# Rescheduling of the row-maximum, projection and small ring jobs over the steps and places of an attention unit

A Trainium2 kernel in raw Bass, reviewed for correctness before it was run.

## The reference

~~~python
import numpy as np
import jax
import jax.numpy as jnp
def _softmax(x, axis=-1):
    return jax.nn.softmax(x, axis=axis)
def _gelu(x):
    return jax.nn.gelu(x, approximate=True)
def _silu(x):
    return jax.nn.silu(x)
def _sigmoid(x):
    return jax.nn.sigmoid(x)
def _layernorm(x, axis=-1, eps=1e-05):
    m = jnp.mean(x, axis=axis, keepdims=True)
    v = jnp.var(x, axis=axis, keepdims=True)
    return (x - m) / jnp.sqrt(v + eps)
def _scatter_add(tgt, idx, src, axis=0):
    return tgt.at[idx].add(src)
def _segment_sum(src, seg, n):
    return jax.ops.segment_sum(src, seg, n)
kernel_name = 'mk_seq_postln_d1_jaxref_r2_4bfdb3'
def setup_inputs(seed: int=0):
    np.random.seed(seed)
    _w = jnp.asarray
    def _L0_attn_setup():
        import jax, jax.numpy as jnp
        import numpy as np
        NUM_HEADS = 16
        HIDDEN = 512
        HEAD = HIDDEN // NUM_HEADS
        key = jax.random.key(seed)
        k1, k2 = jax.random.split(key)
        embeddings = jax.random.normal(k1, (4, 1024, HIDDEN), dtype=jnp.float32)
        w_qkv = jax.random.normal(k2, (HIDDEN, 3 * HIDDEN), dtype=jnp.float32) * (1.0 / np.sqrt(HIDDEN))
        return {'embeddings': embeddings, 'w_qkv': w_qkv}
    _L0_attn_in = _L0_attn_setup()
    def _L0_ffn_setup():
        import jax, jax.numpy as jnp
        import numpy as np
        BLOCK = 16
        _GRID = jnp.array([0.0, 0.5, 1.0, 1.5, 2.0, 3.0, 4.0, 6.0], dtype=jnp.float32)
        _MID = jnp.array([0.25, 0.75, 1.25, 1.75, 2.5, 3.5, 5.0], dtype=jnp.float32)
        def fp4_quant_dequant(x):
            shape = x.shape
            xb = x.reshape(shape[:-1] + (shape[-1] // BLOCK, BLOCK))
            scale = jnp.max(jnp.abs(xb), axis=-1, keepdims=True) / 6.0
            scale = jnp.maximum(scale, jnp.float32(1e-12))
            xn = xb / scale
            idx = jnp.searchsorted(_MID, jnp.abs(xn))
            q = _GRID[idx] * jnp.sign(xn) * scale
            return q.reshape(shape)
        def fp4_linear(x, w):
            xq = fp4_quant_dequant(x)
            wq = fp4_quant_dequant(w)
            return jnp.einsum('bsk,nk->bsn', xq, wq)
        key = jax.random.key(seed)
        k1, k2, k3, k4 = jax.random.split(key, 4)
        H, I = (512, 1408)
        x = jax.random.normal(k1, (4, 2048, H), dtype=jnp.float32)
        w_gate = jax.random.normal(k2, (I, H), dtype=jnp.float32) * 0.02
        w_up = jax.random.normal(k3, (I, H), dtype=jnp.float32) * 0.02
        w_down = jax.random.normal(k4, (H, I), dtype=jnp.float32) * 0.02
        return {'x': x, 'w_gate': w_gate, 'w_up': w_up, 'w_down': w_down}
    _L0_ffn_in = _L0_ffn_setup()
    _d = {'L0_attn_embeddings': _L0_attn_in['embeddings'], 'L0_attn_w_qkv': _L0_attn_in['w_qkv'], 'L0_ffn_w_gate': _L0_ffn_in['w_gate'], 'L0_ffn_w_up': _L0_ffn_in['w_up'], 'L0_ffn_w_down': _L0_ffn_in['w_down']}
    _x0 = _d['L0_attn_embeddings']
    _d['L0_attn_embeddings'] = jax.random.normal(jax.random.fold_in(jax.random.key(seed), 1), (8, 1024, 512), dtype=_x0.dtype)
    del _x0
    return _d
def reference(L0_attn_embeddings, L0_attn_w_qkv, L0_ffn_w_gate, L0_ffn_w_up, L0_ffn_w_down):
    def _L0_attn_ref(embeddings, w_qkv):
        import jax, jax.numpy as jnp
        import numpy as np
        NUM_HEADS = 16
        HIDDEN = 512
        HEAD = HIDDEN // NUM_HEADS
        b, s, h = embeddings.shape
        result = embeddings @ w_qkv
        result = result.reshape(b, s, 3, NUM_HEADS, HEAD)
        q = jnp.transpose(result[:, :, 0], (0, 2, 1, 3))
        k = jnp.transpose(result[:, :, 1], (0, 2, 1, 3))
        v = jnp.transpose(result[:, :, 2], (0, 2, 1, 3))
        scores = jnp.einsum('bnqd,bnkd->bnqk', q, k) / jnp.sqrt(jnp.float32(h))
        probs = jax.nn.softmax(scores, axis=-1)
        ctx = jnp.einsum('bnqk,bnkd->bnqd', probs, v)
        out = jnp.transpose(ctx, (0, 2, 1, 3)).reshape(b, s, h)
        return out
    def _L0_ffn_ref(x, w_gate, w_up, w_down):
        import jax, jax.numpy as jnp
        import numpy as np
        BLOCK = 16
        _GRID = jnp.array([0.0, 0.5, 1.0, 1.5, 2.0, 3.0, 4.0, 6.0], dtype=jnp.float32)
        _MID = jnp.array([0.25, 0.75, 1.25, 1.75, 2.5, 3.5, 5.0], dtype=jnp.float32)
        def fp4_quant_dequant(x):
            shape = x.shape
            xb = x.reshape(shape[:-1] + (shape[-1] // BLOCK, BLOCK))
            scale = jnp.max(jnp.abs(xb), axis=-1, keepdims=True) / 6.0
            scale = jnp.maximum(scale, jnp.float32(1e-12))
            xn = xb / scale
            idx = jnp.searchsorted(_MID, jnp.abs(xn))
            q = _GRID[idx] * jnp.sign(xn) * scale
            return q.reshape(shape)
        def fp4_linear(x, w):
            xq = fp4_quant_dequant(x)
            wq = fp4_quant_dequant(w)
            return jnp.einsum('bsk,nk->bsn', xq, wq)
        gate = fp4_linear(x, w_gate)
        y = fp4_linear(x, w_up)
        h = jax.nn.silu(gate) * y
        return fp4_linear(h, w_down)
    x = L0_attn_embeddings
    x = _layernorm(x + _L0_attn_ref(x, L0_attn_w_qkv), axis=-1)
    x = _layernorm(x + _L0_ffn_ref(x, L0_ffn_w_gate, L0_ffn_w_up, L0_ffn_w_down), axis=-1)
    return x
_drawn_inputs = setup_inputs
def setup_inputs(seed=0):
    import zlib
    import numpy as np
    out = dict(_drawn_inputs(seed))
    spreads = {}
    factors = {}
    for name, (base, spread) in spreads.items():
        noise = np.random.default_rng([zlib.crc32(name.encode()), seed]).standard_normal(out[name].shape)
        drawn = base * np.exp(spread * noise) if base else spread * noise
        out[name] = jnp.asarray(drawn.astype(out[name].dtype))
    for name, factor in factors.items():
        out[name] = (out[name] * factor).astype(out[name].dtype)
    return out
~~~

## The kernel before

This version passed the check below.

Parts that the change does not touch are left out, as marked.

~~~python
import concourse.bass as bass
from concourse import mybir
from collections import deque
from contextlib import ExitStack
F32 = mybir.dt.float32
BF16 = mybir.dt.bfloat16
F16 = mybir.dt.float16
U16 = mybir.dt.uint16
U32 = mybir.dt.uint32
ALU = mybir.AluOpType
ACT = mybir.ActivationFunctionType
AX_X = mybir.AxisListType.X
B, S, H, I = 8, 1024, 512, 1408
HEADS, HD = 16, 32
P = 128
TILES = S // P
KH, KI = H // P, I // P
GROUP = P // HD
GROUPS = HEADS // GROUP
UNITS = 2 * GROUPS
UNIT_TILES = TILES // 2
BATCHES = 4
STEPS = UNITS * TILES
BUFS = 3
RING, RING_FFN = 4, 2
SLOTS = 3
BANK = 512
HALVES = S // BANK
SCALE = 1.0 / float(H) ** 0.5
EPS = 1e-5
BLK = 16
HI, LO = 0, 1
PRODUCTS = ((HI, HI), (HI, LO), (LO, HI))
Q_STACK, K_STACK = (HI, HI, LO), (HI, LO, HI)
STACK = len(Q_STACK) * HD
STACK_M = STACK + 2
STACK_DMAS = len(Q_STACK) * GROUP
STACKS = ("k", "q0", "q1")
MAX_JOBS = 2 * TILES * HALVES
TILE_K = BANK // P
QK_PARTS = ((1, 0), (1, 1), (0, 0), (0, 1))
QK_JOBS = len(QK_PARTS)
STACK_JOBS = {"k": 2, "q0": 3, "q1": 4}
PROJ_JOBS = 6
CHUNKS = ((0, 512), (512, 512), (1024, I - 1024))
H_PIECES = (slice(0, I // 2), slice(I // 2, I))
ROUND = 1.5 * 2.0 ** 22
GAIN_X = 256.0
GAIN_W = 2.0 ** 13
BELOW = 1.0 - 2.0 ** -23
def projection(g, jobs=range(PROJ_JOBS)):
    return [q for j in jobs for q in quarters(g, j)]
def maxima_of(p):
    return [("max", p, n) for n in range(MAX_JOBS)] + [("neg", p, 0)]
QUARTERS = 4
POOL_SUMS = [TILES - 2] * (UNITS - 1) + [TILES // 2]
MAX_STEPS = (5, 5, 5, 5, 5, 4, 3, 0)
MAX_STEPS_LAST = (5, 5, 5, 5, 5, 4, 1, 2)
MADE = (((1, (4, 5)), (1, 1, 1, 1, 1, 1, 1, 1)), ((2, (0, 1)), (1, 1, 1, 1, 1, 1, 1, 1)),
        ((2, (2, 3, 4)), (2, 2, 2, 1, 1, 1, 2, 1)), ((2, (5,)), (3, (0, 1)), (2, 1, 1, 2, 1, 2, 2, 1)),
        ((3, (2, 3, 4)), (2, 2, 2, 1, 1, 1, 2, 1)), ((3, (5,)), (4, (0,)), (4, 0, 0, 0, 0, 1, 1, 2)),
        ((4, (1, 2, 3)), (0, 2, 2, 2, 2, 2, 2, 0)), ((4, (4,)), (1, 1, 1, 1, 0, 0, 0, 0)))
SCORES_AT, VALUES_AT = (0, 1, 3, 4), 2
SUM_STEP, SUM_T_STEP, CTX_STEP = 2, 3, 4
ADD_TILE, ADD_TILE_LAST = 4, 3
LN_MOMENTS, LN_SCALE = 5, 6
X_TURNS = [(UNITS - 3, t) for t in range(1, TILES)] + [(UNITS - 2, 0)]
def pool_sums(u):
    return POOL_SUMS[u % UNITS]
PER_BATCH = {"xT": TILES, "xhT": TILES, "hT": TILES, "max": UNITS, "neg": UNITS, "sum": UNITS, "sumT": UNITS, "ctx": UNITS}
def of_batch(b, places):
    return tuple([(kind, a + b * PER_BATCH.get(kind, GROUPS), j) for kind, a, j in place] for place in places)
def quarters(g, j):
    return [(f"proj{n}", g, j) for n in range(QUARTERS)]
def unit_projections(u):
    *made, by_step = MADE[u]
    return [q for g, jobs in made for j in jobs for q in quarters(g, j)], by_step
def unit_jobs(u, t):
    b, u = divmod(u, UNITS)
    ends = u == UNITS - 1
    counts = MAX_STEPS_LAST if ends else MAX_STEPS
    m = [("max", u + 1, n) for n in range(sum(counts[:t]), sum(counts[:t + 1]))]
    made, by_step = unit_projections(u)
    q = made[sum(by_step[:t]):sum(by_step[:t + 1])]
    other = []
    if u > 0:
        other += [("sumT", u - 1, 0)] if t == SUM_T_STEP else []
        other += [("ctx", u - 1, 0)] if t == CTX_STEP else []
    if (u, t) in X_TURNS:
        other += [("xT", X_TURNS.index((u, t)), 0)]
    total = [("sum", u - 1, 0)] if u > 0 and t == SUM_STEP else []
    neg = [("neg", u + 1, 0)] if t == TILES - 1 and not ends else []
    if t == 0:
        return of_batch(b, (m[0:1] + q[0:1] + m[1:2], m[2:3], [], m[3:4] + q[1:2], other, m[4:5] + q[2:] + m[5:]))
    return of_batch(b, ([], m[0:1] + q[0:1], m[1:2] + total, neg + m[2:3] + other, m[3:4] + q[1:2], m[4:5] + q[2:] + m[5:]))
def first_jobs(b):
    v = quarters(GROUPS, PROJ_JOBS - 1)
    return of_batch(b, (v[0:2], [("sum", UNITS - 1, 0), ("xhT", 0, 0), ("neg", UNITS, 0)] + v[2:]
                        + [("sumT", UNITS - 1, 0)], [("ctx", UNITS - 1, 0)]))
def tile_jobs(i):
    b, i = divmod(i, TILES)
    if i == 0:
        return of_batch(b, ([("xhT", 1, 0)], [], [], []))
    turns = [("hT", i - 1, n) for n in range(len(CHUNKS))]
    if i == TILES - 1:
        return of_batch(b, (turns[0:1], turns[1:2], turns[2:], [("hT", i, 0)]))
    return of_batch(b, (turns[0:1], turns[1:2], [("xhT", i + 1, 0)] + turns[2:], []))
def tail_jobs(b):
    qk = [quarters(GROUPS + 1, j) for j in range(QK_JOBS)]
    return of_batch(b, (qk[0], [("hT", TILES - 1, 1)], [("hT", TILES - 1, 2)], qk[1] + qk[2] + qk[3]))
def ffn_jobs(b):
    jobs = []
    for i in range(TILES * b, TILES * (b + 1)):
        for part in tile_jobs(i):
            jobs += part
    return jobs + [job for part in tail_jobs(b) for job in part]
def vector_steps(steps):
    late = []
    for u, t in steps:
        order = []
        for place in unit_jobs(u, t):
            for kind, a, j in place:
                if kind == "xT" or (kind == "proj3" and j < QK_JOBS):
                    late.append((kind, a, j))
                elif kind in ("max", "neg", "sumT", "ctx"):
                    order.append((kind, a, j))
                    if kind == "max":
                        order += late
                        late = []
        if t == TILES - 1:
            order += late
            late = []
        yield order
class Ring:
    def __init__(self, batches, slots, ffn_slots, first_qk, first_v, first_unit):
        self.number, self.slot, self.before = {}, {}, {}
        self.first_qk, self.first_v, self.first_unit = first_qk, first_v, first_unit
        turn, held, last_in, self.last_in = deque(range(slots)), None, {}, []
        for b, (jobs, ffn) in enumerate(batches):
            if b > 0:
                turn.appendleft(slots - 1)
                turn.append(ffn_slots)
                last_in[slots - 1], last_in[ffn_slots] = ("gate", b - 1, 0), ("y", b - 1, 0)
            for n, (kind, a, j) in enumerate(jobs + ffn):
                if n == len(jobs):
                    turn = deque(slot for slot in turn if slot < ffn_slots)
                    self.last_in.append(dict(last_in))
                if kind in ("proj1", "proj2"):
                    continue
                if kind == "proj3":
                    self.number["proj", a, j] = len(self.number)
                    turn.append(held)
                    continue
                job = ("proj" if kind == "proj0" else kind, a, j)
                slot = turn.popleft()
                self.slot[job], self.before[job] = slot, last_in.get(slot)
                last_in[slot] = job
                if kind == "proj0":
                    held = slot
                else:
                    self.number[job] = len(self.number)
                    turn.append(slot)
    def full(self, job):
        return self.number[job] + 1
    def qk(self, g):
        return g - self.first_qk
    def group(self, g):
        return g - self.first_v
    def unit(self, u):
        return u - self.first_unit
def post_ln_block(nc, x_in, w_qkv, w_gate, w_up, w_down, out):
    ctx = ExitStack()
    with ctx:
        def sb(name, shape, dt):
            return ctx.enter_context(nc.sbuf_tensor(name, shape, dt))
        def pb(name, shape, dt):
            return ctx.enter_context(nc.psum_tensor(name, shape, dt))
        sems = []
        def sem(name):
            s = ctx.enter_context(nc.semaphore(name))
            sems.append(s)
            return s
        wqkv = sb("wqkv", [P, 2, KH, 3 * H], BF16)
        wgu = sb("wgu", [P, 2 * KH, 2 * I], F16)
        wd = sb("wd", [P, 2 * KI, H], BF16)
        x = sb("x", [P, TILES, H], F32)
        qs_even = sb("qs_even", [P, HALVES, GROUP, BANK], BF16)
        ks_even = sb("ks_even", [P, GROUP, S], BF16)
        v_even = sb("v_even", [P, TILES, GROUP, HD], F32)
        ones = sb("ones", [P, HD], F32)
        split = sb("split", [P, 2, 2, S], BF16)
        spill = sb("spill", [P, 2, BANK], F32)
        xT = sb("xT", [P, 2, KH, S], BF16)
        x1 = sb("x1", [P, 4, H], F32)
        identf = sb("identf", [P, P], F32)
        ctx_new = sb("ctx_new", [P, UNIT_TILES, P], F32)
        rec = sb("rec", [P, UNIT_TILES, GROUP], F32)
        mx = sb("mx", [P, MAX_JOBS], F32)
        neg = sb("neg", [P, 2 * TILES], F32)
        negT = sb("negT", [2 * TILES, 2, P], BF16)
        shift = sb("shift", [P, 4], F32)
        stats = sb("stats", [P, 6], F32)
        mv = sb("mv", [P, 4, 2], F32)
        var_eps = sb("var_eps", [P, 4], F32)
        rstd = sb("rstd", [P, 4], F32)
        minus_half = sb("minus_half", [P, 1], F32)
        amax = sb("amax", [P, I // BLK], F32)
        inv = sb("inv", [P, I // BLK], F32)
        sc_h = sb("sc_h", [P, I // BLK], F32)
        sc_x = sb("sc_x", [P, H // BLK], F32)
        gain = sb("gain", [P, 6], F32)
        w_max, w_all, w_pow, w_inv, w_gain, un_gain = (gain[:, i:i + 1] for i in range(6))
        WORDS = 10240
        arena = sb("arena", [P, WORDS], F32)
        def carve(at, n, dt):
            words = n if dt == F32 else n // 2
            ap = arena[:, at:at + words]
            return (ap if dt == F32 else ap.bitcast(dt)), at + words
        at = 0
        qs_odd, at = carve(at, GROUP * S, BF16)
        ks_odd, at = carve(at, GROUP * S, BF16)
        v_odd, at = carve(at, TILES * GROUP * HD, F32)
        pr_f, probs_end = carve(at, (BUFS - 1) * GROUP * BANK, F32)
        assert probs_end <= WORDS
        qs = [qs_even, qs_odd.rearrange("p (a h n) -> p a h n", a=HALVES, h=GROUP)]
        ks = [ks_even, ks_odd.rearrange("p (h n) -> p h n", h=GROUP)]
        v = [v_even, v_odd.rearrange("p (t h d) -> p t h d", t=TILES, h=GROUP)]
        wd_f = wd[:, :, :].rearrange("p k n -> p (k n)").bitcast(F32)
        WIDE = GROUP * BANK
        p_wd, acc_f, ctxT, sumT = (wd_f[:, a:b] for a, b in (
            (0, WIDE), (WIDE, 2 * WIDE), (2 * WIDE, 2 * WIDE + BANK), (2 * WIDE + BANK, 2 * WIDE + 2 * BANK)))
        probs_f = [p_wd] + [pr_f[:, n * WIDE:(n + 1) * WIDE] for n in range(BUFS - 1)]
        probs = [f.rearrange("p (h n) -> p h n", h=GROUP) for f in probs_f]
        acc_odd = acc_f.rearrange("p (h n) -> p h n", h=GROUP)
        acc = [(x1[:, 2:4, :], spill[:, :, :]), (acc_odd[:, 0:2, :], acc_odd[:, 2:4, :])]
        at = 0
        r_h, at = carve(at, I, BF16)
        q_h, at = carve(at, I, F32)
        h, at = carve(at, I, F32)
        hp_f, at = carve(at, 2 * I, BF16)
        hT_f, at = carve(at, 2 * I, BF16)
        spare, at = carve(at, 2 * 2 * H, F32)
        pw_w, at = carve(at, 2 * H, BF16)
        at = max(at, probs_end)
        sg_f, at = carve(at, 2 * BANK, F32)
        assert at <= WORDS
        spill_f = spill[:, :, :].rearrange("p b n -> p (b n)").bitcast(BF16)
        pw, r_x = spill_f[:, 0:I], spill_f[:, I:I + H]
        split_f = split[:, :, :, :].rearrange("p w a n -> p (w a n)").bitcast(F32)
        xn, q_x = split_f[:, 0:H], split_f[:, H:2 * H]
        xhT = [split_f[:, n * H:(n + 1) * H].bitcast(F16).rearrange("p (i n) -> p i n", n=P) for n in (2, 3)]
        hT = [f.rearrange("p (i n) -> p i n", n=P) for f in (hp_f, hT_f)]
        sg = sg_f.rearrange("p (b n) -> p b n", b=2)
        x1_f = x1[:, :, :].rearrange("p b n -> p (b n)")
        raw = [x1_f[:, 0:2 * H], x1_f[:, 2 * H:4 * H], spare[:, 0:2 * H], spare[:, 2 * H:4 * H]]
        x_f = x[:, :, :].rearrange("p t n -> p (t n)")
        raw_qkv = [x_f[:, 0:3 * H], x_f[:, 3 * H:2 * 3 * H]]
        amax_gu = sg_f[:, 0:2 * KI * H // BLK]
        w_q = [q_h, hT_f.bitcast(F32)]
        w_sc = [sc_h, ctx_new[:, :, :].rearrange("p t c -> p (t c)")]
        inv_gu = spill[:, :, :].rearrange("p b n -> p (b n)")[:, 0:2 * KI * H // BLK]
        wd_kept = nc.dram_tensor("wd_kept", [P, 2 * KI, H], BF16, kind="Internal").ap()
        SC = [pb(f"SC{n}", [P, BANK], F32) for n in range(SLOTS)]
        CT = pb("CT", [P, BANK], F32)
        R = [pb(f"R{i}", [P, BANK], F32) for i in range(RING)]
        GU = [(SC[0][:, :], SC[1][:, :]), (SC[2][:, :], R[RING - 1][:, :])]
        Y = [CT[:, :], R[RING_FFN][:, :]]
        def kept(t):
            return x[:, t, :]
        def staged(t):
            return x1[:, t % 2, :]
        def pieces(i):
            b, i = divmod(i, TILES)
            cols = [chunk_cols(c) for c in range(len(CHUNKS))] if in_chunks(i) else H_PIECES
            extra = len(CHUNKS) - len(H_PIECES)
            before = (len(H_PIECES) * TILES + 2 * extra) * b + len(H_PIECES) * i + (extra if i > 0 else 0)
            return [(before + n, c) for n, c in enumerate(cols)]
        def pieces_before(i, col):
            return pieces(i)[0][0] + sum(c.start < col for _, c in pieces(i))
        def in_chunks(i):
            return i % TILES in (0, TILES - 1)
        def rounds_before(i):
            b, i = divmod(i, TILES)
            return (TILES + 2 * (len(CHUNKS) - 1)) * b + i + (len(CHUNKS) - 1 if i > 0 else 0)
        def chunk_cols(c):
            return slice(CHUNKS[c][0], CHUNKS[c][0] + CHUNKS[c][1])
        def chunk_tiles(c):
            return CHUNKS[c][1] // P
        def ring_of(ring, job):
            return R[ring.slot[job]]
        def ring_tiles(ring, job, n):
            return R[ring.slot[job]][:, 0:n * P].rearrange("p (i c) -> p i c", c=P)
        def ring_16(ring, job, n, dt=BF16):
            return R[ring.slot[job]][:, :].bitcast(dt)[:, 0:n * P].rearrange("p (i c) -> p i c", c=P)
        ring_full = sem("ring_full")
# ... lines 296 to 445 left out
        def vector_ring(dve, link, ring, x_of):
# ... lines 447 to 457 left out
            def maximum(p, j):
# ... lines 459 to 461 left out
                if j == MAX_JOBS - 1:
                    dve.wait_ge(max_done, MAX_JOBS * (pi + 1))
                    nc.vector.tensor_reduce(neg[:, :], mx[:, :].rearrange("p (m k) -> p m k", k=HALVES),
                                            AX_X, ALU.max, negate=True).then_inc(neg_done, 1)
                    dve.wait_ge(neg_done, pi + 1)
            def maxima_transposed(p):
                job, pi = ("neg", p, 0), ring.unit(p)
                dve.wait_ge(ring_full, ring.full(job))
                if pi >= 1:
# ... lines 471 to 475 left out
        def tensor_ring(pe, ring, x_of):
            def released(kind, a, j):
# ... lines 478 to 483 left out
                elif kind == "max":
                    pe.wait_ge(max_done, MAX_JOBS * ring.unit(a) + j + 1)
                elif kind == "neg":
                    pe.wait_ge(negT_done, ring.unit(a) + 1)
                elif kind == "ctx":
# ... lines 489 to 506 left out
            def do(job):
# ... lines 508 to 540 left out
                elif kind == "max":
# ... lines 542 to 545 left out
                    last = nc.tensor.matmul(ring_of(ring, job)[:, :], qs[g % 2][0:STACK, a % 2, hl, t * P:(t + 1) * P],
                                            ks[g % 2][0:STACK, hl, half * BANK:(half + 1) * BANK],
                                            start=True, stop=True)
                elif kind == "neg":
                    pe.wait_ge(neg_done, ring.unit(a) + 1)
                    last = nc.tensor.transpose(ring_of(ring, job)[0:2 * TILES, 0:P], neg[:, :], identf[:, :])
                elif kind == "sum":
                    pe.wait_ge(pool_sum, sums_done(a, pool_sums(a), 1))
# ... lines 554 to 572 left out
        DOWN_PARTS = (KI // 2 + 1, KI // 2)
        DOWN_ROUNDS = KH * len(DOWN_PARTS)
        ROUNDS = DOWN_ROUNDS + KI
        GU_BLOCKS = 2 * H // BLK
# ... lines 577 to 836 left out
        with nc.Fori(0, B // BATCHES) as n_loop:
            with nc.Block() as block:
# ... lines 839 to 1107 left out
                def _(dve):
# ... lines 1109 to 1138 left out
                    def units(b):
                        last = UNITS * (b + 1) - 1
                        for (u, t), jobs in zip(steps_of(b), vector_steps(steps_of(b))):
# ... lines 1142 to 1144 left out
                            for kind, a, j in jobs:
                                if kind == "proj3":
                                    projected_low(a, j)
                                elif kind == "max":
                                    maximum(a, j)
                                elif kind == "neg":
                                    maxima_transposed(a)
                                elif kind == "sumT":
# ... lines 1153 to 1394 left out
_INS = ['L0_attn_embeddings', 'L0_attn_w_qkv', 'L0_ffn_w_gate', 'L0_ffn_w_up', 'L0_ffn_w_down']
def kernel(**inputs):
# ... lines 1397 to 1402 left out
    for name in _INS:
        a = _np.ascontiguousarray(inputs[name])
        arrays[f"in_{name}_dram"] = a
        args.append(nc.dram_tensor(f"in_{name}_dram", a.shape, _mybir.dt.from_np(a.dtype), kind="ExternalInput").ap())
    args.append(nc.dram_tensor("out_0_dram", (B, S, H), F32, kind="ExternalOutput").ap())
# ... lines 1408 to 1411 left out
~~~

## The change

The change evens out how TensorE's side jobs sit between the score and value matmuls of each attention step. The 32 maxima of the next unit are dealt out as 5, 4, 6, 4, 6, 4 and a tail, instead of five per step. Even steps get their own layout, with one maximum at place 0 and three grouped at place 2. Odd steps start a projection quarter earlier. The set of jobs, and the order within each kind, stay as they were.

~~~diff
--- before.py
+++ after.py
@@ -53,10 +53,10 @@
 def maxima_of(p):
     return [("max", p, n) for n in range(MAX_JOBS)] + [("neg", p, 0)]
 QUARTERS = 4
 POOL_SUMS = [TILES - 2] * (UNITS - 1) + [TILES // 2]
-MAX_STEPS = (5, 5, 5, 5, 5, 4, 3, 0)
-MAX_STEPS_LAST = (5, 5, 5, 5, 5, 4, 1, 2)
+MAX_STEPS = (5, 4, 6, 4, 6, 4, 3, 0)
+MAX_STEPS_LAST = (5, 4, 6, 4, 6, 4, 1, 2)
 MADE = (((1, (4, 5)), (1, 1, 1, 1, 1, 1, 1, 1)), ((2, (0, 1)), (1, 1, 1, 1, 1, 1, 1, 1)),
         ((2, (2, 3, 4)), (2, 2, 2, 1, 1, 1, 2, 1)), ((2, (5,)), (3, (0, 1)), (2, 1, 1, 2, 1, 2, 2, 1)),
         ((3, (2, 3, 4)), (2, 2, 2, 1, 1, 1, 2, 1)), ((3, (5,)), (4, (0,)), (4, 0, 0, 0, 0, 1, 1, 2)),
         ((4, (1, 2, 3)), (0, 2, 2, 2, 2, 2, 2, 0)), ((4, (4,)), (1, 1, 1, 1, 0, 0, 0, 0)))
@@ -90,10 +90,12 @@
         other += [("xT", X_TURNS.index((u, t)), 0)]
     total = [("sum", u - 1, 0)] if u > 0 and t == SUM_STEP else []
     neg = [("neg", u + 1, 0)] if t == TILES - 1 and not ends else []
     if t == 0:
-        return of_batch(b, (m[0:1] + q[0:1] + m[1:2], m[2:3], [], m[3:4] + q[1:2], other, m[4:5] + q[2:] + m[5:]))
-    return of_batch(b, ([], m[0:1] + q[0:1], m[1:2] + total, neg + m[2:3] + other, m[3:4] + q[1:2], m[4:5] + q[2:] + m[5:]))
+        return of_batch(b, (m[0:1] + q[0:1] + m[1:3], m[3:4], [], m[4:5] + q[1:2], other, q[2:]))
+    if t % 2 == 0:
+        return of_batch(b, (m[0:1], [], m[1:4] + total, neg + other + q[0:1], m[4:5] + q[1:2], m[5:6] + q[2:]))
+    return of_batch(b, ([], m[0:1] + q[0:1], m[1:2], neg + q[1:2] + m[2:3] + other, m[3:4], q[2:]))
 def first_jobs(b):
     v = quarters(GROUPS, PROJ_JOBS - 1)
     return of_batch(b, (v[0:2], [("sum", UNITS - 1, 0), ("xhT", 0, 0), ("neg", UNITS, 0)] + v[2:]
                         + [("sumT", UNITS - 1, 0)], [("ctx", UNITS - 1, 0)]))
~~~

## The check

The check is the build for the chip, then a run in the instruction-level simulator with its race detector on. The run must end, and the outputs must be finite and agree with the reference within bounds. The ways it can end:

A. it passes
B. a data race: two accesses to the same memory (SBUF, PSUM or DRAM) that nothing orders, a PSUM bank conflict among them
C. a semaphore race: a wait that different increments can meet, or an increment or clear that is not ordered with a wait and can change what the wait sees
D. deadlock or hang: instructions wait on each other for ever, whether the build finds the cycle, the simulator stops, or the run times out
E. NaN or inf turns up in an output or on the way
F. wrong values: finite, but they differ from the reference by more than the check allows
G. a read of memory that was never written or still holds another tile's data, or an access out of bounds
H. the build refuses the kernel: no space, an operand or instruction that the hardware rules do not allow, or a check of the builder such as low-precision accumulation
I. the chip stops the program with an error

## The review, before the run

**Coverage.** Both tuples must sum to `MAX_JOBS` = 2·8·2 = 32.
- 5+4+6+4+6+4+3+0 = 32 and 5+4+6+4+6+4+1+2 = 32.
- t = 0 has five maxima, and the slices 0:1, 1:3, 3:4, 4:5 take them all.
- Even steps have at most six, and 0:1, 1:4, 4:5, 5:6 take them.
- Odd steps have at most four, and 0:1, 1:2, 2:3, 3:4 take them.
- `q[0:1]`, `q[1:2]`, `q[2:]` appear once and in order in all three returns, including unit 5's four quarters at t = 0.
- `total` is missing from the odd return, but `SUM_STEP` is 2. `sumT` (t = 3) and `ctx` (t = 4) travel in `other`. `neg` (t = 7) is in the odd return.
- Each return still has six places, as `SCORES_AT` and `VALUES_AT` need.

**Order within kinds.** Maxima stay 0..31, so `MAX_JOBS * ring.unit(a) + j + 1` still names the right increment. The reduction at `j == MAX_JOBS - 1` runs in step 6, before `neg` in step 7. In the last unit it runs in step 7, and `neg` follows in `first_jobs`. `mx` and `neg` are reused only after `neg_done` and the transpose, as before.

**PSUM ring.** `Ring` recomputes slots, `before` and numbers from the new order. Each slot therefore still waits for its last occupant, and `ring_full` counts follow. The ring jobs keep to their own four banks. A projection's four quarters hold one bank, and no other job gets it until `proj3`.

**Least trusted: the deferred VectorE work.** `vector_steps` holds `xT` and Q/K `proj3` back until the next `max`, or the end of t = 7. A hang follows if TensorE needs that slot or data at or before that maximum. With no slot held, a released slot returns after three other pops, so three non-maximum pops in between would be fatal. Occurrences in (unit, step) form:
- (1,3) and (3,5): `proj3` at place 1, m1 next.
- (2,1) and (4,1): `proj3` at place 3, m2 next.
- (2,4) and (4,4): `ctx`, `proj3`, then m4.
- (6,2) and (6,4): `proj3` at place 4, m5 next.
- (1,7) and (3,7): only `neg` follows before the end-of-step flush.
- (6,6): `proj3` follows the last maximum. Only `neg` comes before the flush at the end of t = 7.
- (5,1) to (5,5): each `xT` is followed by m3 or m4.
- (5,6) and (5,7): `xT` 5, `neg`, `proj3`, `xT` 6. With one slot held, `xT` 5 takes a, `neg` takes b, `xT` 6 takes c. Slot a returns at the next unit's m0, after the flush.
- (6,0): `xT` 7 now has no maximum behind it in its step. Its flush is m0 of (6,1), and `m[0:1] + q[0:1]` puts that before the projection that needs tiles 4 to 7. The reverse order would have hung.

No case has more than one pop between.

**VectorE order.** At (5,7), `proj3` and `xT` 6 swap. Each kind keeps its own sequence, so counts per kind hold. A semaphore shared between the two kinds would break this, and the bodies are not shown.

**SBUF reuse.** `proj3` for q0 moves from place 4 to 3 at (2,1) and (4,1). The `qs` half it refills was last read by scores two units earlier. K at (1,7) and (3,7) keeps place 1, so the guard it needed before is unchanged. V at (3,2) moves later, and its first use is in unit 4. The first projection over new `xT` tiles at (5,5) follows the flush of `xT` 3 in (5,4).

**Even-step pressure.** Five maxima plus `sum` or `ctx` now precede the score at place 4. VectorE must consume some before it. The old order already needed that: at (1,4), m0, `proj0`, m1, m2 and `ctx` are five pops for four slots.

**Numerics.** Operands and accumulation order are unchanged.

The remaining doubt is hidden ScalarE placement and the unshown VectorE lines at the head of a step.

A 86%, B 3%, C 1%, D 7%, E 0.5%, F 1.5%, G 0.5%, H 0.5%, I 0%.
Forecast: A

## The result

The version passed the check. It also gave the right result on a Trainium2 chip.

## An earlier try

An earlier version of this change deadlocked:

~~~text
DeadlockException: Deadlock detected!
simulate(): machine quiescent with 17 timeline(s) still parked — deadlock:
  core 0 I-14583: parked on SemWait { wait: SyncWait { sync_type: semaphore, id: 116, ant_name: Some("v_done"), wait_mode: sem_ge_imm, wait_value: Some(4), wait_reg: None }, receive_overhead_ns: 12 }
  core 0 I-1594: parked on SemWait { wait: SyncWait { sync_type: semaphore, id: 122, ant_name: Some("negT_done"), wait_mode: sem_ge_imm, wait_value: Some(4), wait_reg: None }, receive_overhead_ns: 0 }
  core 0 I-2764: parked on SemWait { wait: SyncWait { sync_type: semaphore, id: 125, ant_name: Some("exp_done"), wait_mode: sem_ge_imm, wait_value: Some(106), wait_reg: None }, receive_overhead_ns: 8 }
  core 0 I-4845: parked on SemWait { wait: SyncWait { sync_type: semaphore, id: 100, ant_name: Some("ring_full"), wait_mode: sem_ge_imm, wait_value: Some(127), wait_reg: None }, receive_overhead_ns: 8 }
  core 0 I-4847: parked on DeviceAcquire { device: Engine { engine: Activation, component: WAIT_STAGE }, role: OTHER, parts: DeviceParts { mask: 65535, mode: 0 } }
[cut]
~~~

From that version to this one:

~~~diff
--- before.py
+++ after.py
@@ -87,19 +87,19 @@
         other += [("sumT", u - 1, 0)] if t == SUM_T_STEP else []
         other += [("ctx", u - 1, 0)] if t == CTX_STEP else []
     if (u, t) in X_TURNS:
         other += [("xT", X_TURNS.index((u, t)), 0)]
     total = [("sum", u - 1, 0)] if u > 0 and t == SUM_STEP else []
     neg = [("neg", u + 1, 0)] if t == TILES - 1 and not ends else []
     if t == 0:
         return of_batch(b, (m[0:1] + q[0:1] + m[1:3], m[3:4], [], m[4:5] + q[1:2], other, q[2:]))
     if t % 2 == 0:
-        return of_batch(b, (m[0:1], q[0:1], m[1:4] + total, neg + other, m[4:5] + q[1:2], m[5:6] + q[2:]))
+        return of_batch(b, (m[0:1], [], m[1:4] + total, neg + other + q[0:1], m[4:5] + q[1:2], m[5:6] + q[2:]))
     return of_batch(b, ([], m[0:1] + q[0:1], m[1:2], neg + q[1:2] + m[2:3] + other, m[3:4], q[2:]))
 def first_jobs(b):
     v = quarters(GROUPS, PROJ_JOBS - 1)
     return of_batch(b, (v[0:2], [("sum", UNITS - 1, 0), ("xhT", 0, 0), ("neg", UNITS, 0)] + v[2:]
                         + [("sumT", UNITS - 1, 0)], [("ctx", UNITS - 1, 0)]))
 def tile_jobs(i):
     b, i = divmod(i, TILES)
     if i == 0:
         return of_batch(b, ([("xhT", 1, 0)], [], [], []))
~~~

## Which parts matter

Each of these was run through the same check:

- the change without its part at lines 57 to 58 (from `MAX_STEPS = (5, 5, 5, 5, 5, 4, 3, 0)`) of the kernel before: deadlocked ("DeadlockException: Deadlock detected! / simulate(): machine quiescent with 14 timeline(s) still parked — deadlock: /   core 0 I-13841: parked on DeviceAcquire { device: Engine { engine: PE, component: WAIT_STAGE }, role: OTHER, parts: DeviceParts { mask: 65535, mode: 0 } }")
- the change without its part at lines 94 to 95 (from `return of_batch(b, (m[0:1] + q[0:1] + m[1:2], m[2:3], [], m[3:4] + q[1`) of the kernel before: passed the check

## Why

The job lists are one source for several engines. `Ring` and `vector_steps` both come from `unit_jobs`, so a reorder moves slots, `before` and `ring_full` numbers together. What a reorder can break is an engine that waits for one job ahead of a drain that TensorE needs before it issues that job. In the earlier try ScalarE is such an engine.

**Unit 3, step 2, the earlier try.** `MADE[3]` is `(2, 1, 1, 2, 1, 2, 2, 1)`, so the `proj3` quarter of V job (2, 5) falls in this step. The order was m0, `proj3`, m1, m2, m3, `sum`. At `proj3`, `turn.append(held)` puts V's bank s last: [a, b, c, s]. The three maxima take a, b, c, so `sum` takes s, and its `before` is the V projection.

Counting ring jobs from unit 0 gives 35 + 38 + 39 = 112 before unit 3. Then 5 + 4 + m0 + V + m1 to m3 make `sum` the 127th. The printed part of the trace has one timeline parked on `ring_full` at 127 and one on `v_done` at 4. Group 2's second V job is the fourth V job, if each counts once. `negT_done` 4 is the `neg` at the end of unit 3, and `exp_done` 106 is 4·26 + 2, inside step (3, 2), if each score counts once.

TensorE's order is `proj3`, then `sum`. It stops at `sum` until V's bank is drained. The `ring_full` waiter sits two numbers before an instruction waiting for Activation's wait stage, so it is taken to be ScalarE. In its order a wait for `sum` must come before the drain of V, and each then waits for the other. ScalarE's code is left out, so that order is inferred.

**Why this version holds.** With `neg + other + q[0:1]` at place 3, V's bank is still held while m1 to m3 and `sum` rotate over the other three. `sum` becomes the 126th job and waits only for a bank a maximum left. V is the 127th, after `sum`, which is the order inferred for ScalarE. In the kernel before, `proj3` also came first, but only m1 stood before `sum`, which took the second bank after it. Grouping three maxima there put `sum` on V's bank.

**Counts and layout.** The layout with the old counts deadlocked. Old steps 1 and 3 have five maxima, and the odd return takes only `m[0:1]`, `m[1:2]`, `m[2:3]` and `m[3:4]`. Maxima 9 and 19 are never issued, so a unit gives 30 increments against `dve.wait_ge(max_done, MAX_JOBS * (pi + 1))`, which asks for 32 per unit. Which wait stops first is not settled. The new counts with the old layout passed; its last place ends in `m[5:]`, so it drops nothing.

**Deferred VectorE work.** At (6, 0) the last `xT` now has no maximum behind it in its step. Its drain follows m0 of (6, 1), and `m[0:1] + q[0:1]` issues m0 before the projection quarter. Swapping the two should hang if that quarter waits for the tile (not run).

At (5, 6) and (5, 7) `xT` 5, `neg` and `xT` 6 take three banks. Bank one is next taken by m0 of (6, 0), after the drain at the end of step 7.

## On a chip

The same version gave the right result on a Trainium2 chip, so nothing is open for that run. In general a simulator pass leaves real engine timing open; the Trainium skill's page "PSUM — Partial Sum Buffer" says that the chip does not arbitrate two engines on one bank and quadrant but raises an error.

## The review in hindsight

The forecast was right. What carried it was the slice count (5+4+6+4+6+4 and the tail against each return) and the order `m[0:1] + q[0:1]` at (6, 1). The run with the old counts confirms that the slices and counts belong together.

The sensitive place was passed too quickly: "V at (3,2) moves later, and its first use is in unit 4." That treats the data hazard only. The move decides whether `sum` lands on V's bank ahead of V's drain, and the slot rotation in `Ring` would have shown that `sum` avoids it here. "Least trusted" went to VectorE instead, though the closing line did name hidden ScalarE placement.

"No case has more than one pop between" is also off. At (5, 6) and (5, 7) both `neg` and `xT` 6 pop after `xT` 5 and before the flush. The review's own count two lines earlier shows that this is still safe.

## What to carry to other kernels

When side jobs over a rotating set of banks are reordered, replay the rotation and, for each job, name the bank's previous occupant and the engine that drains it. If the new job waits for that drain and that engine waits for the new job before it drains the old one, the order deadlocks; here three pops between the two jobs, where there had been one, were enough. When a schedule is cut by slices, sum the counts against each slice, since a closed slice drops what an open one would carry.
